# A change to a kernel

A Trainium2 kernel in raw Bass for eight cores. Each change is traced through the code before it is run; then its result is given, and at the end why.

## The inputs

From the reference program:

~~~python
kernel_name = 'mk_conv_preact_d4_conv_nchw128_921e75'
~~~

The reference program's inputs, by name, type and shape, before any split over the cores:

~~~text
x: float32 [4, 128, 128, 128]
L0_conv_ln_w: float32 [128]
L0_conv_ln_b: float32 [128]
L0_conv_W_in: float32 [512, 128]
L0_conv_conv_w: float32 [256, 4]
L0_conv_conv_b: float32 [256]
L0_conv_W_xproj: float32 [40, 256]
L0_conv_W_dt: float32 [256, 8]
L0_conv_b_dt: float32 [256]
L0_conv_A_log: float32 [256, 16]
L0_conv_D: float32 [256]
L0_conv_W_out: float32 [128, 256]
L1_conv_w_kg: float32 [36, 32, 3, 3]
L1_conv_b_kg: float32 [36]
L1_conv_w_pw: float32 [128, 32, 1, 1]
L1_conv_b_pw: float32 [128]
L2_conv_weight: float32 [8, 128, 128, 3, 3]
L2_conv_bias_e: float32 [8, 128]
L2_conv_fc_w: float32 [8, 128]
L2_conv_fc_b: float32 [8]
L2_conv_se_w1: float32 [16, 128]
L2_conv_se_w2: float32 [128, 16]
L3_conv_weight: float32 [128, 128, 3, 3]
L3_conv_conv_bias: float32 [128]
L3_conv_bias: float32 [1]
~~~

## The kernel

This version passes the check below. Parts that the changes do not touch are left out, as marked.

~~~python
from contextlib import ExitStack
import numpy as np
import concourse.bass as bass
from concourse import mybir
from concourse.bass import ds
F32 = mybir.dt.float32
F32R = mybir.dt.float32r
ALU = mybir.AluOpType
ACT = mybir.ActivationFunctionType
CORES = 8
BATCH, C, H, W = 4, 128, 128, 128
ROWS = 4
T = ROWS * W
TILES = H // ROWS
SPLIT = CORES // BATCH
OWN = TILES // SPLIT
HALVES = 2
DS = 16
D_CONV = 4
QUADS = 4
STATES = 4
GROUPS = DS // STATES
UNITS = HALVES * GROUPS
NUNITS = UNITS * TILES
X_BUFS, DA_BANKS, ZS_BUFS, U_BUFS = 5, 3, 3, 2
B_ROW, C_ROW = 32, 48
TAPS = 9
PRODUCTS = (0, 3, 1, 2)
PAIRS = W // 2
WIN_ROWS = ROWS + 2
KERNELS = 4 * TAPS
MODES = 16
RING, SPECTRUM_RING = 2, 4
BC_BANKS = 4
WINS1, W2_AT, W3_AT, CONV_AT = 3, 6, 6, 5
DFT_LAG, KEEP_LAG, NORM_LEAD = 2, 3, 2
WINDOW_AT = OWN + 4, OWN + 5
BY_COLUMNS_AT, LOW_AT, JOIN_AT, REST_AT = (4, 5, 6), 0, (1, 3), 6
PADW = W + 2
LN_EXP = "natural_log_exp_and_others"
SILU = "silu_and_others"
AT = {
    "norm_in": -12, "variance": -11, "xn": -10, "xc1": -10, "xc0": -9, "silu": -8,
# ... lines 44 to 47 left out
FIRST, LAST = min(AT.values()), NUNITS - UNITS + max(AT.values())
def steps():
    return range(FIRST, LAST + 1)
def tile_at(w, stage):
    t, left = divmod(w - AT[stage], UNITS)
    return t if left == 0 and 0 <= t < TILES else None
def unit(q):
    return q if 0 <= q < NUNITS else None
def on_pool(q):
    t, k = divmod(q, UNITS)
    return k in (1, 3, 5) or (k == 7 and t % 2 == 1)
POOLED = [sum(on_pool(j) for j in range(n)) for n in range(NUNITS + 1)]
def pooled(n):
    return POOLED[n]
def vectored(n):
    return n - POOLED[n]
def due(q):
    return q + 2 if on_pool(q) else q + 1
# ... lines 66 to 111 left out
def build(nc, io, out):
    ctx = ExitStack()
    with ctx:
        def sb(name, shape, dt=F32):
            return ctx.enter_context(nc.sbuf_tensor(name, shape, dt))
        def sem(name):
            return ctx.enter_context(nc.semaphore(name))
# ... lines 119 to 129 left out
        w_skip = sb("w_skip", [C, HALVES, C])
        a_neg = sb("a_neg", [C, UNITS * QUADS])
        state = sb("state", [C, UNITS * QUADS])
        cols = sb("cols", [C, 64])
        (ln_w, ln_b, eps_gn, b_kg, b_pw, b_e, b_l3, b_one) = (cols[:, k:k + 1] for k in range(8))
        x_bias, z_bias, conv_b, dt_b, d_skip = (cols[:, 8 + 2 * k:10 + 2 * k] for k in range(5))
        gmean, grstd, dmean, gvar, se, avg, se_mid, se_exp, glog, spare, gshift = (
            cols[:, 18 + k:19 + k] for k in range(11))
        mv = cols[:, 30:32]
        conv_w = cols[:, 32:40].rearrange("p (h k) -> p h k", h=HALVES)
        w_sum, u_bias = (cols[:, lo:lo + 8].rearrange("p (k h) -> p k h", h=HALVES) for lo in (40, 48))
        ones = sb("ones", [C, 1])
        stats = sb("stats", [C, TILES, 6])
        def carve(tensor):
            at = [0]
            def take(n):
                at[0] += n
                assert at[0] <= tensor.shape[1], (at, tensor.shape)
                return tensor[:, at[0] - n:at[0]]
            return take
        with nc.sbuf_tensor("arena0", [C, 31264], F32) as arena0:
            take = carve(arena0)
        def halves(n=T):
            return take(HALVES * n).rearrange("p (h t) -> p h t", h=HALVES)
        def quads(n):
            return take(QUADS * n).rearrange("p (d t) -> p d t", d=QUADS)
# ... lines 156 to 170 left out
        take = carve(arena)
# ... lines 172 to 189 left out
            dft_flat[:, TAPS * C:(TAPS + 6) * C], w_c.rearrange("p k c -> p (k c)")[:, 0:6 * C])]
        w_parts = []
        for w, mid in zip((w2, w3), w_mid):
            outer = w.rearrange("p (y x) o -> p x y o", x=3)
            w_parts.append([outer[:, 0], outer[:, 2], mid[:, 0:3, :], mid[:, 3:6, :]])
        dft_wt = dft_flat.rearrange("p (f c) -> p f c", f=2 * MODES)
        rot_tmp = gated[0]
        lower_half = take(1)
        mid2 = take(ROWS * PAIRS).rearrange("p (r j) -> p r j", r=ROWS)
        o_t = take(T).rearrange("p (j k) -> p j k", j=4)
        ta = [take(32) for _ in range(2)]
        low = [take(C) for _ in range(2)]
        w_hl = [sb(f"w_hl{k}", [C, 3 * len(PRODUCTS), C], F32R) for k in range(2)]
        tap_sel = w_hl[0][:, 0:TAPS, :]
        SIZE = len(PRODUCTS) * WIN_ROWS * PAIRS
        def transformed(flat):
            return flat.rearrange("p (c r j) -> p c r j", c=len(PRODUCTS), r=WIN_ROWS)
        v_parts = [sb(f"v_part{k}", [C, SIZE], F32R)[:, :] for k in range(2)]
        by_column = [v[:, 0:ROWS * PADW].rearrange("p (r w) -> p r w", r=ROWS) for v in v_parts]
        shift_rounded = v_parts[0][:, ROWS * PADW:ROWS * PADW + 3 * C].rearrange("p (k m) -> p k m", k=3)
        with nc.sbuf_tensor("over", [C, RING * TAPS * T], F32) as over:
# ... lines 211 to 217 left out
        v_win = [transformed(v) for v in (sb("v_win", [C, SIZE])[:, :], dft_flat[:, 18 * C:18 * C + SIZE])]
        assert 3 * SIZE <= TAPS * T
        bank = [ctx.enter_context(nc.psum_tensor(f"bank{k}", [C, T], F32)) for k in range(8)]
        work0, work1 = bank[0], bank[1]
        da_ps, c_ps, mid_ps, y_ps = bank[0:DA_BANKS], bank[3], bank[4:6], bank[6:8]
        o_ps = bank[1:4] + bank[6:7]
        low_ps = bank[2:4]
        conv_ps = {2: ((bank[2], bank[3]), (bank[4], bank[5])), 3: ((bank[4], bank[5]), (bank[7], bank[0]))}
        names = """weights_in kernels_in late_in prep_pool prep_dve prep_pe prep_act
            stats_done mv_ready gmean_ps gmean_ready gvar_ready gvar_ps glog_ready grstd_ready
            gshift_ready g_ready cen_ready sq_ready var_ready lnv_ready rs_ready hist_done xn_ready
            xc_ready z_ready u_ready zs_ready xdbl_ready dts_ready dt_ready abs_done relu_done exp_done
            sp_ready delta_ready du_ready skip_done cbc_ready drive_ready da_ready
            scan_ready st_saved prod_ready pprod_ready sums_done gate_done proj_ready x0_upd
            selectors win1 bycol_ps byhigh_ready bylow_ready kern_ready kh_ready kl_ready bc_ready prod1_ready addp_done
            sump_ready pw_ready x1_upd
            avg_ready se1_ps se1_ready se2_ps seexp_ready seadd_ready se_ready
            w_rounded w_split w_halved w_mixed win2 v_ready2 v_high2 v_low2 conv2_ready mid_ready2 mixed2 conv2_done x2_upd
            g3_upper g3_lower rowt_ps rowt_ready dftw_ps dftw_ready dftt_ready spec_ps
            xt_ready rot1_done o_ps o_ready ta_ready low_ps low_ready
            own_rows win3 v_ready3 v_high3 v_low3 conv3_ready mid_ready3 mixed3 conv3_done out_ready pads_done""".split()
        S = {n: sem(n) for n in names}
# ... lines 240 to 242 left out
        stored = [sem(f"stored{p}") for p in range(2)]
        def px(i, rows=ROWS, up=0):
            return xres[:, ds(W * (1 - up) + T * i, rows * W)]
        def tiles(tile, count=TILES):
            for i in range(count):
                tile(i, i % 2, min(i, 2), min(count - 1 - i, 2))
# ... lines 249 to 263 left out
        LATE = 16 * len(late)
        kernels = [(kernel_sel, io["t_kernel_sel"]), (w_kg, io["w_kg"]), (shift_sel, io["t_shift_sel"]), (w_pw, io["w_pw"])]
        KERNELS_IN = 16 * len(kernels)
# ... lines 267 to 270 left out
            sp.sem_inc(S["x1_upd"], RING)
# ... lines 272 to 277 left out
            def replicate(t, h, src, dst, signal):
                for d in range(QUADS):
                    part = src[32 * d:32 * (d + 1), h, :].unsqueeze(1).broadcast_to([32, STATES, T])
                    sp.dma_start(dst[h][:, d, :], part).then_inc(signal[h], 16)
            def spread(dst, t, row, signal):
                for s in range(STATES):
                    part = dts[t % 2][row + STATES * s:row + STATES * s + 1, :].unsqueeze(1).broadcast_to([1, 32, T])
                    sp.dma_start(dst[s::STATES, :], part).then_inc(signal, 16)
# ... lines 286 to 320 left out
            def store(i, p, seen, left):
                sp.wait_ge(S["out_ready"], i + 1)
                sp.dma_start(out[:, T * i:T * (i + 1)], out_buf[p]).then_inc(stored[p], 16)
# ... lines 324 to 328 left out
            def mm(dst, lhs, rhs, start=True, stop=True):
                return pe.matmul(dst, lhs, rhs, start=start, stop=stop)
# ... lines 331 to 334 left out
            def group_norm(layer):
                s = layer + 1
                pe.wait_ge(S["mv_ready"], s)
                mm(work0[:, 0:1], groupmat, mv[:, 0:1]).then_inc(S["gmean_ps"], 1)
                pe.wait_ge(S["gvar_ready"], s)
                mm(work1[:, 0:1], groupmat, gvar).then_inc(S["gvar_ps"], 1)
# ... lines 341 to 343 left out
            def bcast_c(q):
                t, k = divmod(q, UNITS)
                pe.wait_ge(S["dts_ready"], t + 1)
                if vectored(q):
                    pe.wait_ge(S["prod_ready"], vectored(q))
                mm(c_ps[:, :], c_sel[:, k % GROUPS, :], dts[t % 2]).then_inc(S["cbc_ready"], 1)
            def skip(t, h):
                pe.wait_ge(S["u_ready"], HALVES * (t + 1))
                if t:
                    pe.wait_ge(S["gate_done"], HALVES * (t - 1) + h + 1)
                mm(y_ps[h][:, :], w_skip[:, h, :], u[t % U_BUFS][:, h, :], stop=False).then_inc(S["skip_done"], 1)
            def sums(q):
                h, n = divmod(q % UNITS, GROUPS)
                if on_pool(q):
                    pe.wait_ge(S["pprod_ready"], pooled(q + 1))
                else:
                    pe.wait_ge(S["prod_ready"], vectored(q + 1))
                for d in range(QUADS):
                    m = mm(y_ps[h][32 * d:32 * (d + 1), :], sum_sel[:, :], chain[q % X_BUFS][:, d, :],
                           start=False, stop=(n == GROUPS - 1))
                m.then_inc(S["sums_done"], 1)
            def convolved(t, h):
                pe.wait_ge(S["xn_ready"], t + 1)
                for k in range(D_CONV):
                    m = mm(mid_ps[h][:, :], w_c[:, k, C * h:C * (h + 1)], xn[:, k:k + T],
                           start=(k == 0), stop=(k == D_CONV - 1))
                m.then_inc(S["xc_ready"], 1)
# ... lines 371 to 423 left out
            def by_columns(t, ky):
                if ky == 0:
                    pe.wait_ge(S["win1"], t + 1)
                m = mm(bank[2][:, :].rearrange("p (r w) -> p r w", r=ROWS), w_kg[:, ky, :],
                       win[t % WINS1][:, ky:ky + ROWS, 1:W + 1], start=(ky == 0), stop=(ky == 2))
                if ky == 2:
                    m.then_inc(S["bycol_ps"], 1)
            def join_columns(t, part):
                pe.wait_ge(S["byhigh_ready" if part == 0 else "bylow_ready"], t + 1)
                for kx in range(3):
                    m = mm(bank[3][:, :].rearrange("p (r w) -> p r w", r=ROWS), shift_rounded[:, kx, :],
                           by_column[part][:, :, kx:kx + W], start=(part == 0 and kx == 0), stop=(part == 1 and kx == 2))
                if part == 1:
                    m.then_inc(S["kern_ready"], 1)
            def pointwise(t, p):
                pe.wait_ge(S["x1_upd"], t + 1)
                mm(bank[p][:, :], w_pw[:, :], prods[p][:, TAPS - 1, :], stop=False)
                pe.wait_ge(S["sump_ready"], t + 1)
                mm(bank[p][:, :], w_pw[:, :], prods[p][:, 0, :], start=False).then_inc(S["pw_ready"], 1)
            def pointwise_tap(t, p, k):
                if k == 0:
                    pe.wait_ge(S["x1_upd"], t + 1)
                pe.wait_ge(S["prod1_ready"], TAPS * t + k + 1 + BC_BANKS)
                m = mm(bank[p][:, :], w_pw[:, :], prods[p][:, k, :], start=(k == 0), stop=(k == TAPS - 1))
                if k == TAPS - 1:
                    m.then_inc(S["pw_ready"], 1)
# ... lines 450 to 493 left out
            def tile2(t, p, seen, left):
                conv(t, p, 2).then_inc(S["conv2_ready"], 1)
            tiles(tile2)
            group_norm(3)
            def turn_rows(t):
                k = t % SPECTRUM_RING
                if t < OWN:
                    pe.wait_ge(S["g3_upper"], t + 1)
                else:
                    pe.wait_ge(S["g3_lower"], t - OWN + 1)
                if t >= SPECTRUM_RING:
                    pe.wait_ge(S["rowt_ready"], t - SPECTRUM_RING + 1)
                for r in range(ROWS):
                    m = pe.transpose(bank[k][:, W * r:W * (r + 1)], g_norm[k][:, W * r:W * (r + 1)], ident)
                m.then_inc(S["rowt_ps"], 1)
            def dft_rows(t):
                k = t % SPECTRUM_RING
                pe.wait_ge(S["rowt_ready"], t + 1)
                if t >= SPECTRUM_RING:
                    pe.wait_ge(S["dftw_ready"], t - SPECTRUM_RING + 1)
                for r in range(ROWS):
                    m = mm(bank[4 + k][32 * r:32 * (r + 1), 0:C], fw, row_t[k][:, W * r:W * (r + 1)])
                m.then_inc(S["dftw_ps"], 1)
# ... lines 517 to 537 left out
            def low_rows(t, p):
                pe.wait_ge(S["ta_ready"], t + 1)
                for j in range(4):
                    m = mm(low_ps[p][32 * j:32 * (j + 1), 0:C], ta[p], o_t[:, j, :])
                m.then_inc(S["low_ps"], 1)
            pe.wait_ge(S["o_ready"], 1)
            low_rows(0, 0)
            def tile3(t, p, seen, left):
                if seen == 2:
                    conv(t, p, 3, False)
                if left:
                    low_rows(t + 1, 1 - p)
                pe.wait_ge(S["low_ready"], t + 1)
                mm(conv_ps[3][p][0][:, :], low[p], tab_b, start=False).then_inc(S["conv3_ready"], 1)
            tiles(tile3, OWN)
        @block.scalar
        def _(act):
# ... lines 555 to 560 left out
            def group_norm(layer):
                s = layer + 1
                act.wait_ge(S["gvar_ps"], s)
                act.activation(glog, work1[:, 0:1], ACT.Ln, bias=eps_gn).then_inc(S["glog_ready"], 1)
                act.wait_ge(S["glog_ready"], s)
                act.activation(grstd, glog, ACT.Exp, scale=-0.5).then_inc(S["grstd_ready"], 1)
# ... lines 567 to 569 left out
            def save(q):
                k = q % UNITS
                act.wait_ge(S["scan_ready"], QUADS * (q + 1))
                act.activation(state[:, QUADS * k:QUADS * (k + 1)].unsqueeze(2),
                               chain[q % X_BUFS][:, :, T - 1:T], ACT.Copy).then_inc(S["st_saved"], 1)
            def decay(i):
                q, d = divmod(i, QUADS)
                t, k = divmod(q, UNITS)
                h = k // GROUPS
                act.wait_ge(delta_in[h], rep_done * (t + 1))
                if i >= DA_BANKS:
                    act.wait_ge(S["scan_ready"], i - DA_BANKS + 1)
                act.activation(da_ps[i % DA_BANKS][:, :], delta_rep[h][:, d, :], ACT.Exp,
                               scale=a_neg[:, QUADS * k + d:QUADS * k + d + 1]).then_inc(S["da_ready"], 1)
# ... lines 584 to 603 left out
            def after_decay(w, n):
                t = tile_at(w, "norm_in")
                if t is not None and n == 0:
                    act.wait_ge(S["gshift_ready"], 1)
                    if t:
                        act.wait_ge(S["xn_ready"], t)
                        act.wait_ge(S["z_ready"], HALVES * t)
                        act.activation(xn[:, 0:D_CONV - 1], xn[:, T:T + D_CONV - 1], ACT.Copy).then_inc(S["hist_done"], 1)
                        act.wait_ge(S["hist_done"], t)
                    act.activation(g_tile, px(t), ACT.Identity, scale=grstd, bias=gshift).then_inc(S["g_ready"], 1)
                if t is not None and n == 3:
                    act.wait_ge(S["cen_ready"], t + 1)
                    act.activation(sq, mid_ps[0][:, :], ACT.Square).then_inc(S["sq_ready"], 1)
                t = tile_at(w, "variance")
                if t is not None and n == 1:
                    act.wait_ge(S["var_ready"], t + 1)
                    act.activation(rs, mid_ps[1][:, :], ACT.Ln, bias=eps_gn).then_inc(S["lnv_ready"], 1)
                if t is not None and n == 2:
                    act.wait_ge(S["lnv_ready"], t + 1)
                    act.activation(rs, rs, ACT.Exp, scale=-0.5).then_inc(S["rs_ready"], 1)
                t = tile_at(w, "xdbl")
                if t is not None and n == 1:
                    act.wait_ge(S["xdbl_ready"], t + 1)
                    if t >= 2:
                        act.wait_ge(S["cbc_ready"], vectored(UNITS * (t - 1)))
                        for signal in (*b_in, *c_in.values()):
                            act.wait_ge(signal, spread_done * (t - 1))
                    act.activation(dts[t % 2], mid_ps[1][:, :], ACT.Copy).then_inc(S["dts_ready"], 1)
                t = tile_at(w, "dt")
                if t is not None and n < HALVES:
                    if t:
                        act.wait_ge(du_in[n], rep_done * t)
                    act.wait_ge(S["dt_ready"], HALVES * t + n + 1)
                    act.activation(tmp[:, n, :], mid_ps[n][:, :], ACT.Abs, bias=dt_b[:, n:n + 1]).then_inc(S["abs_done"], 1)
                    act.wait_ge(S["abs_done"], HALVES * t + n + 1)
                    act.activation(mid_ps[n][:, :], mid_ps[n][:, :], ACT.Relu,
                                   bias=dt_b[:, n:n + 1]).then_inc(S["relu_done"], 1)
                if t is not None and n == 2:
                    act.wait_ge(S["abs_done"], HALVES * (t + 1))
                    act.activation(tmp, tmp, ACT.Exp, scale=-1.0).then_inc(S["exp_done"], 1)
                if t is not None and n == 3:
                    act.wait_ge(S["exp_done"], t + 1)
                    act.activation(tmp, tmp, ACT.Ln, bias=1.0).then_inc(S["sp_ready"], 1)
            for w in steps():
                q = unit(w)
                if q is not None:
                    save(q)
                t = tile_at(w, "silu")
                if t is not None:
                    gates(t)
                for n in range(QUADS):
                    i = QUADS * (w + 1) + DA_BANKS + n
                    if 0 <= i < QUADS * NUNITS:
                        decay(i)
                    after_decay(w, n)
            group_norm(1)
            def high_columns(t):
                act.wait_ge(S["bycol_ps"], t + 1)
                act.activation(by_column[0][:, :, 1:W + 1], bank[2][:, :].rearrange("p (r w) -> p r w", r=ROWS),
                               ACT.Copy).then_inc(S["byhigh_ready"], 1)
            def high_kernels(t, p):
                act.wait_ge(S["kern_ready"], t + 1)
                act.activation(hl[p][:, :], bank[3][:, :], ACT.Identity, bias=b_kg).then_inc(S["kh_ready"], 1)
            def fill_window(dst, t):
                first, last = int(t == 0), WIN_ROWS - int(t == TILES - 1)
                for r in range(WIN_ROWS):
                    if not first <= r < last:
                        act.activation(dst[:, r, 1:W + 1], ident, ACT.Copy, scale=0.0)
                return act.activation(dst[:, first:last, 1:W + 1],
                                      px(t, WIN_ROWS, 1).rearrange("p (r w) -> p r w", w=W)[:, first:last, :],
                                      ACT.Identity, scale=grstd, bias=gshift)
            def window1(t):
                if t == 0:
                    act.wait_ge(S["gshift_ready"], 2)
                if t >= WINS1:
                    act.wait_ge(S["prod1_ready"], TAPS * (t - WINS1 + 1) + BC_BANKS)
                fill_window(win[t % WINS1], t).then_inc(S["win1"], 1)
# ... lines 681 to 684 left out
            high_columns(1)
            def tile1(t, p, seen, left):
                if t + WINS1 - 1 < TILES:
                    window1(t + WINS1 - 1)
                if t == W2_AT:
                    act.wait_ge(S["late_in"], LATE)
                    act.activation(w_half[0], w2, ACT.Copy, scale=0.5).then_inc(S["w_halved"], 1)
                if left:
                    high_kernels(t + 1, 1 - p)
                if left == 2:
                    high_columns(t + 2)
            tiles(tile1)
            def round_weights(parts):
                for c, w in enumerate(parts):
                    a = act.activation(w_hl[0][:, 3 * c:3 * (c + 1), :], w, ACT.Copy)
                a.then_inc(S["w_rounded"], 1)
            act.wait_ge(S["w_mixed"], 3)
            act.wait_ge(S["bc_ready"], TAPS * TILES)
            round_weights(w_parts[0])
            group_norm(2)
            def window2(t, p):
                if t == 0:
                    act.wait_ge(S["gshift_ready"], 3)
                if t >= 2:
                    act.wait_ge(S["v_ready2"], 3 * (t - 1))
                fill_window(win[p], t).then_inc(S["win2"], 1)
            window2(0, 0)
            act.wait_ge(S["se1_ps"], 1)
            act.activation(se_mid, work0[:, 0:1], ACT.Relu).then_inc(S["se1_ready"], 1)
            act.wait_ge(S["se2_ps"], 1)
            act.activation(se_exp, work1[:, 0:1], ACT.Exp, scale=-1.0).then_inc(S["seexp_ready"], 1)
            def high_products(t, p, layer):
                act.wait_ge(S[f"v_ready{layer}"], 3 * (t + 1))
                if t >= 2:
                    act.wait_ge(S[f"conv{layer}_ready"], t - 1)
                act.activation(v_hl[p][0], v_win[p], ACT.Copy).then_inc(S[f"v_high{layer}"], 1)
            def copy_m2(t, layer):
                act.wait_ge(S[f"conv{layer}_ready"], t + 1)
                if t:
                    act.wait_ge(S[f"mixed{layer}"], 2 * t)
                act.activation(mid2, conv_ps[layer][t % 2][1][:, ROWS * PAIRS:].rearrange("p (r j) -> p r j", r=ROWS),
                               ACT.Copy).then_inc(S[f"mid_ready{layer}"], 1)
            window2(1, 1)
            def tile2(t, p, seen, left):
                if seen == 2:
                    copy_m2(t - 2, 2)
                high_products(t, p, 2)
                if left == 2:
                    window2(t + 2, p)
                if t == W3_AT:
                    act.wait_ge(S["w_split"], 1)
                    act.activation(w_half[1], w3, ACT.Copy, scale=0.5).then_inc(S["w_halved"], 1)
            tiles(tile2)
            for t in range(TILES - 2, TILES):
                copy_m2(t, 2)
            group_norm(3)
            act.wait_ge(S["w_mixed"], 6)
            round_weights(w_parts[1])
            def normalise_tile(t):
                k = t % SPECTRUM_RING
                if t == OWN:
                    act.wait_ge(S["gshift_ready"], 4)
                act.wait_ge(S["rowt_ps"], t - SPECTRUM_RING + 1)
                act.activation(g_norm[k], px(t), ACT.Identity, scale=grstd, bias=gshift).then_inc(S["g3_lower"], 1)
            def copy_turned(t):
                k = t % SPECTRUM_RING
                act.wait_ge(S["rowt_ps"], t + 1)
                if t >= SPECTRUM_RING:
                    act.wait_ge(S["dftw_ps"], t - SPECTRUM_RING + 1)
                act.activation(row_t[k], bank[k][:, :], ACT.Copy).then_inc(S["rowt_ready"], 1)
            for t in range(TILES):
                if OWN <= t + NORM_LEAD < TILES:
# ... lines 757 to 763 left out
            a.then_inc(S["o_ready"], 1)
            def tile3(t, p, seen, left):
                act.wait_ge(S["low_ps"], t + 1)
                if seen == 2:
                    act.wait_ge(S["conv3_ready"], t - 1)
                act.activation(low[p], low_ps[p][:, 0:C], ACT.Copy).then_inc(S["low_ready"], 1)
                copy_m2(t, 3)
                if left == 2:
                    high_products(t + 2, p, 3)
            tiles(tile3, OWN)
        @block.gpsimd
        def _(pool):
# ... lines 776 to 785 left out
            pool.tensor_tensor(w_c[:, :, :], conv_rows, w_in_raw[:, 0:2 * C].unsqueeze(1).broadcast_to(
                [C, D_CONV, HALVES * C]), ALU.mult).then_inc(S["prep_pool"], 1)
            pool.wait_ge(S["prep_pool"], 2)
            pool.tensor_scalar(w_c[:, :, :], w_c[:, :, :], ln_w, None, ALU.mult).then_inc(S["prep_pool"], 1)
# ... lines 790 to 814 left out
            def tile1(t, p, seen, left):
                pr = prods[p]
                for half in range(2):
                    pool.wait_ge(S["prod1_ready"], TAPS * t + 4 * (half + 1) + BC_BANKS)
                    lo = 4 * half
                    pool.tensor_tensor(pr[:, lo:lo + 2, :], pr[:, lo:lo + 2, :], pr[:, lo + 2:lo + 4, :],
                                       ALU.add).then_inc(S["addp_done"], 1)
                pool.wait_ge(S["addp_done"], 3 * t + 2)
                pool.tensor_tensor(pr[:, 0:2, :], pr[:, 0:2, :], pr[:, 4:6, :],
                                   ALU.add).then_inc(S["addp_done"], 1)
                pool.wait_ge(S["addp_done"], 3 * t + 3)
                pool.tensor_tensor(pr[:, 0, :], pr[:, 0, :], pr[:, 1, :], ALU.add).then_inc(S["sump_ready"], 1)
            tiles(tile1, TILES - 1)
            def transform(t, p, layer):
                pool.wait_ge(S[f"win{layer}"], t + 1)
                if t >= 2:
                    pool.wait_ge(S[f"v_low{layer}"], t - 1)
                even, odd = (win[p][:, :, lo:lo + W].rearrange("p r (j c) -> p r j c", c=2)[:, :, :, 0] for lo in (2, 1))
                first, third = (win[p][:, :, lo:lo + W].rearrange("p r (j c) -> p c r j", c=2) for lo in (0, 2))
                pool.tensor_tensor(v_win[p][:, 0:2, :, :], first, third, ALU.subtract)
                pool.tensor_tensor(v_win[p][:, 2, :, :], odd, even, ALU.add)
                pool.tensor_tensor(v_win[p][:, 3, :, :], even, odd, ALU.subtract).then_inc(S[f"v_ready{layer}"], 3)
            def tile2(t, p, seen, left):
                transform(t, p, 2)
# ... lines 839 to 845 left out
            def phases(t, p):
                if t >= 2:
                    pool.wait_ge(S["low_ps"], t - 1)
                pool.tensor_tensor(ta[p], tab_a[:, ds(32 * t, 32)], ones[:, 0:1].broadcast_to([C, 32]),
                                   ALU.mult).then_inc(S["ta_ready"], 1)
            phases(0, 0)
            def tile3(t, p, seen, left):
                if left:
                    phases(t + 1, 1 - p)
                if left == 2:
                    transform(t + 2, p, 3)
            tiles(tile3, OWN)
        @block.vector
        def _(dve):
            def tile_stats(i):
                dve.bn_stats(stats[:, i, :], px(i)).then_inc(S["stats_done"], 1)
            def prepare():
                done = S["prep_dve"]
# ... lines 864 to 868 left out
                dve.tensor_tensor(b_l3, b_l3, b_one, ALU.add)
                dve.tensor_copy(w_sum[:, 0, :], conv_w[:, :, D_CONV - 1]).then_inc(done, 1)
                for k in range(1, D_CONV):
                    dve.wait_ge(done, k)
                    dve.tensor_tensor(w_sum[:, k, :], w_sum[:, k - 1, :], conv_w[:, :, D_CONV - 1 - k],
                                      ALU.add).then_inc(done, 1)
                dve.wait_ge(done, D_CONV)
                dve.tensor_tensor(u_bias, w_sum, x_bias.unsqueeze(1).broadcast_to([C, D_CONV, HALVES]),
                                  ALU.mult).then_inc(done, 1)
                dve.wait_ge(done, D_CONV + 1)
                dve.tensor_tensor(u_bias, u_bias, conv_b.unsqueeze(1).broadcast_to([C, D_CONV, HALVES]), ALU.add)
                dve.wait_ge(S["prep_act"], 1)
                dve.tensor_scalar(a_neg[:, :], a_neg[:, :], -1.0, None, ALU.mult).then_inc(done, 1)
                dve.wait_ge(done, D_CONV + 2)
                dve.wait_ge(S["prep_pool"], 3)
                dve.memset(xn[:, 0:D_CONV - 1], 0.0)
            for k in range(8):
                if k == 6:
                    prepare()
                dve.wait_ge(x_first[k], 16)
                for j in range(4):
                    tile_stats(4 * k + j)
            def group_norm(layer):
                s = layer + 1
                dve.wait_ge(S["stats_done"], TILES * s)
                dve.memset(spare, 0.0)
                dve.bn_aggr(mv, stats[:, :, :].rearrange("p t s -> p (t s)")).then_inc(S["mv_ready"], 1)
                dve.wait_ge(S["mv_ready"], s)
                dve.wait_ge(S["gmean_ps"], s)
                dve.tensor_copy(gmean, work0[:, 0:1]).then_inc(S["gmean_ready"], 1)
                dve.wait_ge(S["gmean_ready"], 2 * s - 1)
                dve.tensor_tensor(dmean, mv[:, 0:1], gmean, ALU.subtract).then_inc(S["gmean_ready"], 1)
                dve.wait_ge(S["gmean_ready"], 2 * s)
                dve.scalar_tensor_tensor(out=gvar, in0=dmean, scalar=dmean, in1=mv[:, 1:2], op0=ALU.mult,
                                         op1=ALU.add).then_inc(S["gvar_ready"], 1)
                dve.wait_ge(S["grstd_ready"], s)
                dve.scalar_tensor_tensor(out=gshift, in0=gmean, scalar=-1.0, in1=grstd, op0=ALU.mult,
                                         op1=ALU.mult).then_inc(S["gshift_ready"], 1)
            def normalise(dst, src):
                return dve.tensor_scalar(dst, src, gmean, grstd, ALU.subtract, ALU.mult)
            def window(i, p, counter):
                normalise(win[p][:, :, 1:W + 1],
                          px(i, 6, 1).rearrange("p (r w) -> p r w", r=6)).then_inc(S[counter], 1)
            def pad_rows():
                for r in (0, H + 1):
                    dve.tensor_scalar(xres[:, W * r:W * (r + 1)], ident, 0.0, gmean, ALU.mult,
                                      ALU.add).then_inc(S["pads_done"], 1)
                dve.wait_ge(S["pads_done"], WINS1 + 2)
            group_norm(0)
            done = S["prep_dve"]
            dve.wait_ge(S["prep_pe"], 1)
            def scan(q, d):
                k = q % UNITS
                i = QUADS * q + d
                dve.wait_ge(S["da_ready"], i + 1)
                if d == 0:
                    dve.wait_ge(S["drive_ready"], q + 1)
                    if q >= UNITS:
                        dve.wait_ge(S["st_saved"], q - UNITS + 1)
                x = chain[q % X_BUFS][:, d, :]
                dve.tensor_tensor_scan(x, da_ps[i % DA_BANKS][:, :], x,
                                       state[:, QUADS * k + d:QUADS * k + d + 1],
                                       ALU.mult, ALU.add).then_inc(S["scan_ready"], 1)
            def read_out(q):
                dve.wait_ge(S["cbc_ready"], vectored(q + 1))
                dve.wait_ge(S["st_saved"], q + 1)
                x = chain[q % X_BUFS]
                dve.tensor_tensor(x, x, c_ps[:, :].unsqueeze(1).broadcast_to([C, QUADS, T]),
                                  ALU.mult).then_inc(S["prod_ready"], 1)
            def after_scan(w, d):
                t = tile_at(w, "xn")
                if t is not None and d == 1:
                    dve.wait_ge(S["rs_ready"], t + 1)
                    dve.wait_ge(S["cen_ready"], t + 1)
                    dve.tensor_tensor(xn[:, D_CONV - 1:], mid_ps[0][:, :], rs, ALU.mult).then_inc(S["xn_ready"], 1)
                t = tile_at(w, "delta")
                if t is not None and d == 1:
# ... lines 946 to 955 left out
            for w in steps():
# ... lines 957 to 961 left out
                for h in range(HALVES):
                    t = tile_at(w, f"gate{h}")
                    if t is not None:
                        dve.wait_ge(S["sums_done"], UNITS * t + GROUPS * (h + 1))
                        dve.wait_ge(S["zs_ready"], HALVES * (t + 1))
                        z = zs[t % ZS_BUFS][:, h, :]
                        dve.tensor_tensor(z, y_ps[h][:, :], z, ALU.mult).then_inc(S["gate_done"], 1)
                t = tile_at(w, "project")
                if t is not None:
                    dve.wait_ge(S["proj_ready"], t + 1)
                    dve.tensor_tensor(px(t), mid_ps[1][:, :], px(t), ALU.add).then_inc(S["x0_upd"], 1)
                t = tile_at(w, "stats")
                if t is not None:
# ... lines 975 to 990 left out
            def low_columns(t):
                dve.wait_ge(S["byhigh_ready"], t + 1)
                dve.tensor_tensor(by_column[1][:, :, 1:W + 1], bank[2][:, :].rearrange("p (r w) -> p r w", r=ROWS),
                                  by_column[0][:, :, 1:W + 1].bitcast(F32), ALU.subtract).then_inc(S["bylow_ready"], 1)
            def rest(t, p):
                dve.wait_ge(S["kh_ready"], t + 1)
                dve.scalar_tensor_tensor(out=hl[p][64:128, :], in0=bank[3][64:128, :],
                                         scalar=b_kg[64:128, :], in1=hl[p][64:128, :].bitcast(F32),
                                         op0=ALU.add, op1=ALU.subtract).then_inc(S["kl_ready"], 1)
            def update1(t, p):
                dve.wait_ge(S["pw_ready"], t + 1)
                dve.scalar_tensor_tensor(out=px(t), in0=bank[p][:, :], scalar=b_pw, in1=px(t),
                                         op0=ALU.add, op1=ALU.add).then_inc(S["x1_upd"], 1)
            def stats1(t):
                dve.wait_ge(S["x1_upd"], t + 1 + RING)
                tile_stats(t)
            low_columns(0)
            rest(0, 0)
            def mix_weights(of):
                g = [w_half[of].rearrange("p (y x) o -> p x y o", x=3)[:, x, :, :] for x in range(3)]
                plus, minus = w_mid[of][:, 0:3, :], w_mid[of][:, 3:6, :]
                dve.wait_ge(S["w_halved"], of + 1)
                dve.tensor_tensor(plus, g[0], g[2], ALU.add).then_inc(S["w_mixed"], 1)
                dve.wait_ge(S["w_mixed"], 3 * of + 1)
                dve.tensor_tensor(minus, plus, g[1], ALU.subtract).then_inc(S["w_mixed"], 1)
                dve.wait_ge(S["w_mixed"], 3 * of + 2)
                dve.tensor_tensor(plus, plus, g[1], ALU.add).then_inc(S["w_mixed"], 1)
            def tile1(t, p, seen, left):
                if seen == 2:
                    dve.wait_ge(S["pw_ready"], t - 1)
                for k in range(TAPS):
                    dve.wait_ge(S["bc_ready"], TAPS * t + k + 1)
                    dve.tensor_tensor(prods[p][:, k, :].rearrange("p (r w) -> p r w", r=ROWS),
                                      bank[4 + (TAPS * t + k) % BC_BANKS][:, :].rearrange("p (r w) -> p r w", r=ROWS),
                                      win[t % WINS1][:, k // 3:k // 3 + ROWS, k % 3:k % 3 + W],
                                      ALU.mult).then_inc(S["prod1_ready"], 1)
                    if k == LOW_AT and left:
                        low_columns(t + 1)
                    if k == REST_AT and left:
                        rest(t + 1, 1 - p)
                    if k == 2 and seen == 2:
                        update1(t - 2, p)
                    if k == 5 and seen == 2:
                        stats1(t - 2)
                if t == W2_AT + 2:
                    mix_weights(0)
            tiles(tile1)
            def split_weights(of):
                dve.wait_ge(S["w_rounded"], of + 1)
                for c, w in enumerate(w_parts[of]):
                    m = dve.tensor_tensor(w_hl[1][:, 3 * c:3 * (c + 1), :], w,
                                          w_hl[0][:, 3 * c:3 * (c + 1), :].bitcast(F32), ALU.subtract)
                m.then_inc(S["w_split"], 1)
            split_weights(0)
            for back_to in (2, 1):
                t = TILES - back_to
                update1(t, t % 2)
                stats1(t)
            group_norm(2)
            dve.tensor_tensor(avg, dmean, grstd, ALU.mult).then_inc(S["avg_ready"], 1)
            def low_products(t, p, layer):
                dve.wait_ge(S[f"v_high{layer}"], t + 1)
                dve.tensor_tensor(v_hl[p][1], v_win[p], v_hl[p][0].bitcast(F32),
                                  ALU.subtract).then_inc(S[f"v_low{layer}"], 1)
            def outputs(t, p, layer, bias):
                product = [b[:, lo:lo + ROWS * PAIRS] for b in conv_ps[layer][p] for lo in (0, ROWS * PAIRS)]
                m0, m3, m1, _ = (v.rearrange("p (r j) -> p r j", r=ROWS) for v in product)
                pair = gated[p].rearrange("p (r j c) -> p c r j", r=ROWS, c=2)
                dve.wait_ge(S[f"mid_ready{layer}"], t + 1)
                for c, op in enumerate((ALU.add, ALU.subtract)):
                    dve.scalar_tensor_tensor(out=pair[:, c], in0=m1, scalar=bias, in1=mid2, op0=ALU.add,
                                             op1=op).then_inc(S[f"mixed{layer}"], 1)
                dve.wait_ge(S[f"mixed{layer}"], 2 * t + 2)
                for c, (m, op) in enumerate(((m0, ALU.add), (m3, ALU.subtract))):
                    dve.tensor_tensor(pair[:, c], pair[:, c], m, op).then_inc(S[f"conv{layer}_done"], 1)
            def update2(t, p):
                dve.wait_ge(S["conv2_done"], 2 * t + 2)
                dve.wait_ge(S["win2"], min(t + 2, TILES))
                dve.scalar_tensor_tensor(out=px(t), in0=gated[p], scalar=se, in1=px(t), op0=ALU.mult,
                                         op1=ALU.add).then_inc(S["x2_upd"], 1)
            def stats2(t):
                dve.wait_ge(S["x2_upd"], t + 1)
                tile_stats(t)
            low_products(0, 0, 2)
            dve.wait_ge(S["seexp_ready"], 1)
            dve.tensor_scalar(se, se_exp, 1.0, None, ALU.add).then_inc(S["seadd_ready"], 1)
            dve.wait_ge(S["seadd_ready"], 1)
            dve.reciprocal(se, se).then_inc(S["se_ready"], 1)
            dve.wait_ge(S["se_ready"], 1)
            def tile2(t, p, seen, left):
                if left:
                    low_products(t + 1, 1 - p, 2)
                outputs(t, p, 2, b_e)
                if t == W3_AT + 2:
                    mix_weights(1)
                if seen:
                    stats2(t - 1)
                update2(t, p)
            tiles(tile2)
            stats2(TILES - 1)
            group_norm(3)
            pad_rows()
            def normalise_tile(t):
                k = t % SPECTRUM_RING
                if t >= SPECTRUM_RING:
                    dve.wait_ge(S["rowt_ps"], t - SPECTRUM_RING + 1)
                normalise(g_norm[k], px(t)).then_inc(S["g3_upper"], 1)
            def keep_rows(t):
                dve.wait_ge(S["dftw_ps"], t + 1)
                dve.tensor_copy(dft_w[:, t, :], bank[4 + t % SPECTRUM_RING][:, 0:C]).then_inc(S["dftw_ready"], 1)
            def take_half(lo, hi):
                own = OWN * T
                dve.copy_predicated(xres[:, lo:hi], lower_half.bitcast(mybir.dt.int32).broadcast_to([C, hi - lo]),
                                    xres[:, own + lo:own + hi]).then_inc(S["own_rows"], 1)
# ... lines 1105 to 1126 left out
            def rotate(dst, src, axis, k):
                cos, sin = (rot[:, T * (2 * axis + a):T * (2 * axis + a + 1)] for a in range(2))
                x4, s4, r4 = (v.rearrange("p (y r x) -> p y r x", y=MODES, r=2) for v in (src, sin, rot_tmp))
                for r in range(2):
                    dve.tensor_tensor(r4[:, :, r, :], x4[:, :, 1 - r, :], s4[:, :, r, :], ALU.mult)
                dve.tensor_tensor(dst, src, cos, ALU.mult).then_inc(S["rot1_done"], 1)
                dve.wait_ge(S["rot1_done"], k)
                dve.tensor_tensor(dst, dst, rot_tmp, ALU.add).then_inc(S["xt_ready"], 1)
            dve.wait_ge(S["spec_ps"], 1)
            dve.tensor_copy(x_tap[:, 0, :], work0[:, :]).then_inc(S["xt_ready"], 1)
# ... lines 1137 to 1142 left out
            def store_tile(t, p):
                dve.wait_ge(S["conv3_done"], 2 * t + 2)
                if t >= 2:
                    dve.wait_ge(stored[p], 16 * (t // 2))
                dve.tensor_tensor(out_buf[p], gated[p], px(t), ALU.add).then_inc(S["out_ready"], 1)
            def tile3(t, p, seen, left):
                if seen and left:
                    low_products(t + 1, 1 - p, 3)
                outputs(t, p, 3, b_l3)
                if t + 3 < OWN:
                    dve.wait_ge(S["v_ready3"], 3 * (t + 2))
                    window(t + 3, 1 - p, "win3")
                store_tile(t, p)
            tiles(tile3, OWN)
def kernel(**inputs):
# ... lines 1158 to 1160 left out
    def halves(a):
        return a.reshape(HALVES, C, -1).transpose(1, 0, 2)
    def column(a):
        return a.reshape(-1, 1)
    def taps(a):
        return a.reshape(a.shape[0], a.shape[1], TAPS).transpose(1, 2, 0)
# ... lines 1167 to 1209 left out
    io = {k[3:]: nc.dram_tensor(k, v.shape, F32, kind="ExternalInput").ap() for k, v in in_maps[0].items()}
    out = nc.dram_tensor("out", (C, OWN * T), F32, kind="ExternalOutput").ap()
    build(nc, io, out)
    done = run_bass_kernel_spmd(nc, in_maps, core_ids=list(range(CORES)))
# ... lines 1214 to 1219 left out
~~~

## The check

Each version is built for the chip and then run in the instruction-level simulator with its race detector on. The run must end, and the outputs must be finite and agree with the reference within bounds. A version can fail by a data race, a semaphore race, a deadlock, NaN or inf, wrong values, a read of memory that it has not written, or a refusal by the build. The simulator fills memory that was never written with NaN and refuses most reads of bytes that still belong to an earlier tile.

## Change 1, to the kernel above

~~~diff
--- before.py
+++ after.py
@@ -31,6 +31,7 @@
 KERNELS = 4 * TAPS
 MODES = 16
 RING, SPECTRUM_RING = 2, 4
+NEG_AT = {1: 1, 2: 2}
 BC_BANKS = 4
 WINS1, W2_AT, W3_AT, CONV_AT = 3, 6, 6, 5
 DFT_LAG, KEEP_LAG, NORM_LEAD = 2, 3, 2
@@ -136,10 +137,12 @@
         gmean, grstd, dmean, gvar, se, avg, se_mid, se_exp, glog, spare, gshift = (
             cols[:, 18 + k:19 + k] for k in range(11))
         mv = cols[:, 30:32]
+        neg_mean, neg_dmean, totals = cols[:, 56:57], cols[:, 57:58], cols[:, 58:60]
         conv_w = cols[:, 32:40].rearrange("p (h k) -> p h k", h=HALVES)
         w_sum, u_bias = (cols[:, lo:lo + 8].rearrange("p (k h) -> p k h", h=HALVES) for lo in (40, 48))
         ones = sb("ones", [C, 1])
         stats = sb("stats", [C, TILES, 6])
+        tile_sums = sb("tile_sums", [C, 2, TILES])
         def carve(tensor):
             at = [0]
             def take(n):
@@ -196,7 +199,8 @@
         rot_tmp = gated[0]
         lower_half = take(1)
         mid2 = take(ROWS * PAIRS).rearrange("p (r j) -> p r j", r=ROWS)
-        o_t = take(T).rearrange("p (j k) -> p j k", j=4)
+        dump = take(T)
+        o_t = dump.rearrange("p (j k) -> p j k", j=4)
         ta = [take(32) for _ in range(2)]
         low = [take(C) for _ in range(2)]
         w_hl = [sb(f"w_hl{k}", [C, 3 * len(PRODUCTS), C], F32R) for k in range(2)]
@@ -224,7 +228,7 @@
         low_ps = bank[2:4]
         conv_ps = {2: ((bank[2], bank[3]), (bank[4], bank[5])), 3: ((bank[4], bank[5]), (bank[7], bank[0]))}
         names = """weights_in kernels_in late_in prep_pool prep_dve prep_pe prep_act
-            stats_done mv_ready gmean_ps gmean_ready gvar_ready gvar_ps glog_ready grstd_ready
+            stats_done neg_ready totals_ready sum_kept mv_ready gmean_ps gmean_ready gvar_ready gvar_ps glog_ready grstd_ready
             gshift_ready g_ready cen_ready sq_ready var_ready lnv_ready rs_ready hist_done xn_ready
             xc_ready z_ready u_ready zs_ready xdbl_ready dts_ready dt_ready abs_done relu_done exp_done
             sp_ready delta_ready du_ready skip_done cbc_ready drive_ready da_ready
@@ -657,6 +661,14 @@
                         decay(i)
                     after_decay(w, n)
             group_norm(1)
+            def sum_tile(t, layer):
+                act.wait_ge(S[f"x{layer}_upd"], t + 1 + (RING if layer == 1 else 0))
+                act.wait_ge(S["neg_ready"], NEG_AT[layer])
+                act.wait_ge(S["stats_done"], TILES * (layer + 1) + t)
+                act.activation(dump, px(t), ACT.Copy, accum_out=tile_sums[:, 0, t:t + 1]).then_inc(S["sum_kept"], 1)
+                act.wait_ge(S["sum_kept"], TILES * (layer - 1) + t + 1)
+                act.activation(dump, px(t), ACT.Square, bias=neg_mean,
+                               accum_out=tile_sums[:, 1, t:t + 1]).then_inc(S["stats_done"], 1)
             def high_columns(t):
                 act.wait_ge(S["bycol_ps"], t + 1)
                 act.activation(by_column[0][:, :, 1:W + 1], bank[2][:, :].rearrange("p (r w) -> p r w", r=ROWS),
@@ -691,9 +703,13 @@
                     act.activation(w_half[0], w2, ACT.Copy, scale=0.5).then_inc(S["w_halved"], 1)
                 if left:
                     high_kernels(t + 1, 1 - p)
+                if seen == 2:
+                    sum_tile(t - 2, 1)
                 if left == 2:
                     high_columns(t + 2)
             tiles(tile1)
+            for t in range(TILES - 2, TILES):
+                sum_tile(t, 1)
             def round_weights(parts):
                 for c, w in enumerate(parts):
                     a = act.activation(w_hl[0][:, 3 * c:3 * (c + 1), :], w, ACT.Copy)
@@ -734,9 +750,13 @@
                 if t == W3_AT:
                     act.wait_ge(S["w_split"], 1)
                     act.activation(w_half[1], w3, ACT.Copy, scale=0.5).then_inc(S["w_halved"], 1)
+                if seen == 2:
+                    sum_tile(t - 2, 2)
             tiles(tile2)
             for t in range(TILES - 2, TILES):
                 copy_m2(t, 2)
+            for t in range(TILES - 2, TILES):
+                sum_tile(t, 2)
             group_norm(3)
             act.wait_ge(S["w_mixed"], 6)
             round_weights(w_parts[1])
@@ -888,11 +908,26 @@
                 dve.wait_ge(x_first[k], 16)
                 for j in range(4):
                     tile_stats(4 * k + j)
+            def moments(of):
+                done = S["totals_ready"]
+                dve.tensor_reduce(totals, tile_sums[:, :, :], mybir.AxisListType.X, ALU.add).then_inc(done, 1)
+                dve.wait_ge(done, 4 * of + 1)
+                dve.tensor_scalar(mv, totals, 1.0 / (H * W), None, ALU.mult).then_inc(done, 1)
+                dve.wait_ge(done, 4 * of + 2)
+                dve.tensor_tensor(dmean, mv[:, 0:1], neg_mean, ALU.add).then_inc(done, 1)
+                dve.wait_ge(done, 4 * of + 3)
+                dve.tensor_scalar(neg_dmean, dmean, -1.0, None, ALU.mult).then_inc(done, 1)
+                dve.wait_ge(done, 4 * of + 4)
+                dve.scalar_tensor_tensor(out=mv[:, 1:2], in0=dmean, scalar=neg_dmean, in1=mv[:, 1:2], op0=ALU.mult,
+                                         op1=ALU.add).then_inc(S["mv_ready"], 1)
             def group_norm(layer):
                 s = layer + 1
                 dve.wait_ge(S["stats_done"], TILES * s)
                 dve.memset(spare, 0.0)
-                dve.bn_aggr(mv, stats[:, :, :].rearrange("p t s -> p (t s)")).then_inc(S["mv_ready"], 1)
+                if layer >= 2:
+                    moments(layer - 2)
+                else:
+                    dve.bn_aggr(mv, stats[:, :, :].rearrange("p t s -> p (t s)")).then_inc(S["mv_ready"], 1)
                 dve.wait_ge(S["mv_ready"], s)
                 dve.wait_ge(S["gmean_ps"], s)
                 dve.tensor_copy(gmean, work0[:, 0:1]).then_inc(S["gmean_ready"], 1)
@@ -901,6 +936,8 @@
                 dve.wait_ge(S["gmean_ready"], 2 * s)
                 dve.scalar_tensor_tensor(out=gvar, in0=dmean, scalar=dmean, in1=mv[:, 1:2], op0=ALU.mult,
                                          op1=ALU.add).then_inc(S["gvar_ready"], 1)
+                if layer in NEG_AT:
+                    dve.tensor_scalar(neg_mean, gmean, -1.0, None, ALU.mult).then_inc(S["neg_ready"], 1)
                 dve.wait_ge(S["grstd_ready"], s)
                 dve.scalar_tensor_tensor(out=gshift, in0=gmean, scalar=-1.0, in1=grstd, op0=ALU.mult,
                                          op1=ALU.mult).then_inc(S["gshift_ready"], 1)
@@ -1001,9 +1038,6 @@
                 dve.wait_ge(S["pw_ready"], t + 1)
                 dve.scalar_tensor_tensor(out=px(t), in0=bank[p][:, :], scalar=b_pw, in1=px(t),
                                          op0=ALU.add, op1=ALU.add).then_inc(S["x1_upd"], 1)
-            def stats1(t):
-                dve.wait_ge(S["x1_upd"], t + 1 + RING)
-                tile_stats(t)
             low_columns(0)
             rest(0, 0)
             def mix_weights(of):
@@ -1030,8 +1064,6 @@
                         rest(t + 1, 1 - p)
                     if k == 2 and seen == 2:
                         update1(t - 2, p)
-                    if k == 5 and seen == 2:
-                        stats1(t - 2)
                 if t == W2_AT + 2:
                     mix_weights(0)
             tiles(tile1)
@@ -1045,7 +1077,6 @@
             for back_to in (2, 1):
                 t = TILES - back_to
                 update1(t, t % 2)
-                stats1(t)
             group_norm(2)
             dve.tensor_tensor(avg, dmean, grstd, ALU.mult).then_inc(S["avg_ready"], 1)
             def low_products(t, p, layer):
@@ -1068,9 +1099,6 @@
                 dve.wait_ge(S["win2"], min(t + 2, TILES))
                 dve.scalar_tensor_tensor(out=px(t), in0=gated[p], scalar=se, in1=px(t), op0=ALU.mult,
                                          op1=ALU.add).then_inc(S["x2_upd"], 1)
-            def stats2(t):
-                dve.wait_ge(S["x2_upd"], t + 1)
-                tile_stats(t)
             low_products(0, 0, 2)
             dve.wait_ge(S["seexp_ready"], 1)
             dve.tensor_scalar(se, se_exp, 1.0, None, ALU.add).then_inc(S["seadd_ready"], 1)
@@ -1083,11 +1111,8 @@
                 outputs(t, p, 2, b_e)
                 if t == W3_AT + 2:
                     mix_weights(1)
-                if seen:
-                    stats2(t - 1)
                 update2(t, p)
             tiles(tile2)
-            stats2(TILES - 1)
             group_norm(3)
             pad_rows()
             def normalise_tile(t):
~~~

### Trace

1. The diff, hunk by hunk.
 - `NEG_AT = {1: 1, 2: 2}` is new: thresholds for `neg_ready`.
 - `neg_mean`, `neg_dmean`, `totals` take cols 56, 57 and 58:60. `tile_sums` [C, 2, 32] is new.
 - `dump = take(T)` now names the bytes of `o_t`.
 - Semaphores `neg_ready`, `totals_ready`, `sum_kept` are new.
 - ACT gets `sum_tile`. It is called in `tile1` (seen == 2) and twice after `tiles(tile1)`, then in `tile2` and twice after the two last `copy_m2`.
 - DVE gets `moments`, and `group_norm` uses it for layers 2 and 3. `neg_mean` is written for layers 1 and 2.
 - DVE loses `stats1` and `stats2` with all their calls.

2. Columns and operands. The printed users of `cols` end at 48 + 8 = 56, so 56:60 is clear of them and inside 64. `tile_sums` adds 256 bytes a partition. `tensor_reduce` takes [C, 2, 32] along X into [C, 2], so the shapes agree. ScalarE computes `func(scale * in + bias)` and can give an accumulator output, as the Trainium skill's "ScalarE: Activation LUTs" states. Square with `bias=neg_mean` is therefore (x - m)^2, with a [C, 1] SBUF bias.

3. Arithmetic. With m = -`neg_mean`, totals / 16384 gives E[x] and E[(x-m)^2]. Then `dmean` = E[x] - m, and `mv[:, 1:2]` becomes E[(x-m)^2] - dmean^2, the variance. `group_norm` then recomputes `dmean` against the new `gmean`, so `avg` still reads the value it read before. The formula holds.

4. Counts of `stats_done`. Layers 0 and 1 leave 64. `sum_tile(t, 1)` waits 32 * 2 + t: 64 for t = 0, 79 for t = 15, 95 for t = 31, and each Square adds one. `group_norm(2)` waits 96. Layer 2 waits 96 + t and ends at 128, which `group_norm(3)` needs. `sum_kept` waits t + 1 for layer 1 and 32 + t + 1 for layer 2, one increment per Copy. `totals_ready` takes four per call, waits 1..4 then 5..8. All agree.

5. Is `dump` written twice without order? The Square of tile t waits for `sum_kept` from its Copy, and the next Copy waits for the `stats_done` of that Square. The later use as `o_t` lies beyond `group_norm(3)`, which needs `stats_done` 128. No overlap is seen there.

6. Can `neg_mean` or `tile_sums` change under a reader? `neg_mean` for layer 2 is written after `stats_done` 96, so every layer-1 Square has completed. Layer-2 Copies wait for `neg_ready` 2 and `x2_upd`, both behind `moments(0)` on DVE, whose reduce was waited on through `totals_ready`. These accesses are ordered.

7. First and middle trips of `tile1` on ACT. At t = 2, `sum_tile(0, 1)` waits `x1_upd` >= 0 + 1 + 2 = 3. SP gives 2 by `sp.sem_inc(S["x1_upd"], RING)`, and DVE's `update1(0)` at k == 2 of its own tile 2 gives the third. Does that step need anything ACT issues later? Before k == 2, DVE needs `low_columns(3)`, which waits `byhigh_ready` 4. ACT issued `high_columns(3)` at the end of its tile 1. `rest(3)` at k == 6 needs `high_kernels(3)`, placed before the sum. At t = 16 the same holds: the sum waits 17, `update1(14)` brings 2 + 15 = 17, and `high_columns(17)` was issued in tile 15. PE's `tile1` is left out, so its placement of `pointwise` cannot be checked; the printed DVE and ACT lines form no cycle here.

8. Last trip. `seen == 2` holds for t = 2..31, so ACT's `tile1` sums tiles 0..29, and DVE's `tile1` runs `update1` on 0..29. After both loops `x1_upd` stands at 2 + 30 = 32.

9. After the loops, on ACT. The next lines are:
 `for t in range(TILES - 2, TILES): sum_tile(t, 1)`
 `sum_tile(30, 1)` begins with a wait for `x1_upd` >= 30 + 1 + 2 = 33. Only after this loop come the waits for `w_mixed` 3 and `bc_ready`, then `round_weights(w_parts[0])`, whose last activation increments `w_rounded`.

10. After the loops, on DVE. The order is `split_weights(0)`, then `for back_to in (2, 1)` with `update1(30, 0)` and `update1(31, 1)`. `split_weights(0)` opens with `dve.wait_ge(S["w_rounded"], of + 1)`, a wait for 1. Could `w_rounded` reach 1 earlier? The printed increment is in `round_weights`, and its first call on ACT is the one behind `sum_tile(30, 1)` and `sum_tile(31, 1)`.

11. Could `x1_upd` reach 33 without `update1(30)`? The printed increments are SP's 2 and one per `update1`. The passing code's removed `stats1(30)` waited for exactly 33 directly behind `update1(30)`, which matches this count. So ACT waits at 33 while `x1_upd` is 32, and DVE waits at `w_rounded` 1 while it is 0. Each engine's wait stands in its own instruction stream in front of what the other needs. Before the change ACT had no wait on `x1_upd` at this place, and DVE did its own statistics after the updates, so this edge is new. No schedule avoids it, since the cycle lies in program order on both engines.

12. The remaining place, layer 2. At t = 2, `sum_tile(0, 2)` follows `window2(4)` and waits `x2_upd` 1, from `update2(0)` in DVE's tile 0. `update2(0)` needs `win2` 2, issued earlier, and `mid_ready2` 1 from `copy_m2(0)` ahead in the same ACT tile. DVE's tile 0 also needs `v_high2` 2, already issued. After the loop, sums 30 and 31 follow `copy_m2(31)`, and no `round_weights` is needed by `update2(31)`. This phase closes, though it is never reached.

13. Weighing. Counts, arithmetic and buffer reuse of the new statistics hold. The fault is the tail of layer 1: ACT's `sum_tile(30, 1)` needs `update1(30)`, which DVE holds behind `split_weights(0)`, which needs ACT's `round_weights`. It is certain on every schedule and comes before any output is stored. The forecast is a deadlock after the 32nd tile of layer 1.

Verdict before the run: it deadlocks (chance of passing: 3 in 100).

### Result

The version deadlocked.

~~~text
DeadlockException: Deadlock detected!
simulate(): machine quiescent with 31 timeline(s) still parked — deadlock:
  core 0 I-14042: parked on SemWait { wait: SyncWait { sync_type: semaphore, id: 165, ant_name: Some("x1_upd"), wait_mode: sem_ge_imm, wait_value: Some(33), wait_reg: None }, receive_overhead_ns: 4 }
  core 0 I-16476: parked on SemWait { wait: SyncWait { sync_type: semaphore, id: 177, ant_name: Some("win2"), wait_mode: sem_ge_imm, wait_value: Some(1), wait_reg: None }, receive_overhead_ns: 35 }
  core 0 I-1990: parked on SemWait { wait: SyncWait { sync_type: semaphore, id: 191, ant_name: Some("dftw_ready"), wait_mode: sem_ge_imm, wait_value: Some(1), wait_reg: None }, receive_overhead_ns: 0 }
  core 0 I-21240: parked on SemWait { wait: SyncWait { sync_type: semaphore, id: 173, ant_name: Some("w_rounded"), wait_mode: sem_ge_imm, wait_value: Some(1), wait_reg: None }, receive_overhead_ns: 7 }
[cut]
~~~

## Trying a fix

Steps 9 to 11 found it. I-14042, parked on x1_upd 33, is ACT's `sum_tile(30, 1)`; I-21240, parked on w_rounded 1, is DVE's `split_weights(0)`. The win2 and dftw_ready waits lie downstream. The repair must issue `round_weights(w_parts[0])` before the two tail sums.

~~~diff
--- before.py
+++ after.py
@@ -709,6 +709,4 @@
                     high_columns(t + 2)
             tiles(tile1)
-            for t in range(TILES - 2, TILES):
-                sum_tile(t, 1)
             def round_weights(parts):
                 for c, w in enumerate(parts):
@@ -718,4 +716,6 @@
             act.wait_ge(S["bc_ready"], TAPS * TILES)
             round_weights(w_parts[0])
+            for t in range(TILES - 2, TILES):
+                sum_tile(t, 1)
             group_norm(2)
             def window2(t, p):
~~~

ACT's rounding then waits only for w_mixed 3, given after DVE's tile 8, and bc_ready 288, as in the passing kernel. DVE reaches `update1(30)` and `update1(31)`, x1_upd rises to 34, and the sums bring stats_done to 96. No count or space changes. The remaining risk is a second fault in the layer-2 sums, the moments, or the bytes of `dump` against left-out lines; the printed waits there appear closed. Chance of passing: 85 in 100.

The patched version passed the check.

The run confirms the cure: the two tail sums stay on ACT behind the rounding, no wait is added, and no part of the change is given up. The patched version was not run on a chip. "The repair must issue `round_weights(w_parts[0])` before the two tail sums" is too strong: by the printed lines, moving DVE's last two `update1` calls before `split_weights(0)` would also break the cycle, but no run tested that.

## Why change 1 failed

The deciding rule comes from the code and the message: an engine's wait must not stand in front of an increment that its partner needs before it can give what the wait asks for. Before the change the tail statistics ran on VectorE, each directly behind its own `update1`, so ScalarE reached `round_weights(w_parts[0])` without waiting for `update1(30)` or `update1(31)`. A chip would hang too, since each engine runs its own instruction stream and both waits can never be met; not run there.

The trace in hindsight. The forecast was right, and steps 9 to 11 decided it. Step 7 left PE's `tile1` open as left out; that the run reached the tail with the loop's updates done settles that doubt. The orderings of steps 5, 6 and 12 lie at least partly beyond the stop in the failing run. The patched version keeps those lines and passed, so they met no fault there either.

To carry over. When per-tile work moves to another engine, check the trips after the loop: list what each engine waits for and signals there, in program order, and see that no new wait stands in front of the signal its partner needs first.
